# A change to a kernel

A Trainium2 kernel in raw Bass. Each change is traced through the code before it is run; then its result is given, and at the end why.

## The inputs

From the reference program:

~~~python
kernel_name = 'mk_prb_d2_jaxref_r8_1d309a'
~~~

The reference program's inputs, by name, type and shape:

~~~text
L0_attn_x: float32 [4, 512, 128]
L0_attn_gamma: float32 [128]
L0_attn_w_qkv: float32 [128, 3072]
L0_attn_temperature: float32 [16, 1, 1]
L0_attn_w_out: float32 [1024, 128]
L0_ffn_gate_w: float32 [64, 128]
L0_ffn_gate_bias: float32 [64]
L0_ffn_Wg: float32 [64, 88, 128]
L0_ffn_Wu: float32 [64, 88, 128]
L0_ffn_Wd: float32 [64, 128, 88]
L0_ffn_Sg: float32 [176, 128]
L0_ffn_Su: float32 [176, 128]
L0_ffn_Sd: float32 [128, 176]
L1_attn_enc_q: float32 [8, 128, 16]
L1_attn_enc_v: float32 [8, 128, 16]
L1_attn_metric_w1: float32 [128, 64]
L1_attn_metric_b1: float32 [64]
L1_attn_metric_w2: float32 [64, 128]
L1_attn_metric_b2: float32 [128]
L1_attn_base_metric: float32 [8, 16]
L1_attn_hebb_U: float32 [8, 16, 4]
L1_attn_hebb_V: float32 [8, 4, 16]
L1_attn_decoder: float32 [128, 128]
L1_ffn_fast_b: float32 [16, 16]
L1_ffn_w_fc: float32 [512, 128]
L1_ffn_w_proj: float32 [128, 512]
L1_ffn_u: float32 [512, 16]
L1_ffn_v: float32 [16, 128]
L1_ffn_gate: float32 []
~~~

## The kernel

This version passes the check below. Parts that the changes do not touch are left out, as marked.

~~~python
import numpy as np
import concourse.bass as bass
from concourse import mybir
from contextlib import ExitStack
F = mybir.dt.float32
FR = mybir.dt.float32r
BF = mybir.dt.bfloat16
ALU = mybir.AluOpType
ACT = mybir.ActivationFunctionType
AX = mybir.AxisListType.X
B, T, C = 4, 512, 128
NT = T // 128
HQ, DH = 16, 64
NE, NI = 64, 88
NF = 46
NR = 44
NH, HD = 8, 16
WIN, KTOP = 64, 32
PADK = WIN - 1
TQ = 16
WK = PADK + TQ
GT = 4
NG = T // (TQ * GT)
FAR = float(2.0 ** 59)
MAGIC = 12582912.0
TAKEN = -1.0
OUTSIDE = -1.0e30
SEL = 11
LAG = 3
# ... lines 30 to 41 stand in the diff
def constants():
    c = np.zeros((128, NCONST), np.float32)
    p = np.arange(128)
    def put(name, v):
        a, w = CONST[name]
        c[:v.shape[0], a:a + w] = v
# ... lines 48 to 50 left out
    put("tri", np.repeat(((j < i) * 1.0).reshape(1, 64), 128, 0))
    put("neglo", (p[:, None] % 32 >= 16) * -1.0)
    put("ones", np.ones((128, 128)))
    t = np.arange(TQ)
    put("e16", (t[:, None] == p[None, :] % TQ) * 1.0)
# ... lines 56 to 62 stand in the diff
    s = np.zeros((128, SEL, 128), np.float32)
    f = np.arange(SEL * 128).reshape(SEL, 128)
    for a in range(4):
        for e in range(16):
            hit = (f // NI == e) * 1.0
# ... lines 68 to 70 left out
def program(nc, d, out):
    ctx = ExitStack()
    with ctx:
        def sb(name, shape, dt=F):
            return ctx.enter_context(nc.sbuf_tensor(name, shape, dt))
# ... lines 76 to 80 left out
        queue = {k: [] for k in ("pe", "dve", "act", "pool", "sp")}
# ... lines 82 to 85 left out
        def put(eng, fn, waits, signal):
            need = []
            for name, value in waits:
                if seen[eng].get(name, 0) < value:
                    seen[eng][name] = value
                    need.append((name, value))
            queue[eng].append((need, fn, signal))
        def engine(eng):
            def emit(fn, *waits, signal=True):
                if not signal:
                    put(eng, fn, waits, None)
                    return None
                count[eng] += 1
                put(eng, fn, waits, (eng, 1))
                return eng, count[eng]
            return emit
        PE, DVE, SC, PO = engine("pe"), engine("dve"), engine("act"), engine("pool")
        loads = {}
        def DMA(name, dst, src, *waits):
            sem(name)
            loads[name] = loads.get(name, 0) + 16
            put("sp", lambda e: e.dma_start(dst, src), waits, (name, 16))
            return name, loads[name]
        def mm(dst, lhsT, rhs, *waits, start=True, stop=True, signal=False, loose=False):
            return PE(lambda e: e.matmul(dst, lhsT, rhs, start=start, stop=stop, skip_group_check=loose),
                      *waits, signal=signal)
        def tr(dst, src, ident, *waits, signal=False):
            return PE(lambda e: e.transpose(dst, src, ident), *waits, signal=signal)
        def tt(emit, dst, a, b, op, *waits):
            return emit(lambda e: e.tensor_tensor(dst, a, b, op), *waits)
        def ts(emit, dst, a, s1, s2, op0, op1, *waits):
            if op1 is None:
                return emit(lambda e: e.tensor_scalar(dst, a, s1, None, op0), *waits)
            return emit(lambda e: e.tensor_scalar(dst, a, s1, s2, op0, op1), *waits)
        def stt(dst, a, s, b, op0, op1, *waits, acc=None):
            return DVE(lambda e: e.scalar_tensor_tensor(dst, a, s, b, op0, op1, accum_out=acc), *waits)
        def act(dst, src, f, *waits, bias=0.0, scale=1.0, acc=None):
            return SC(lambda e: e.activation(dst, src, f, bias=bias, scale=scale, accum_out=acc), *waits)
        def copy(emit, dst, src, *waits):
            return emit(lambda e: e.tensor_copy(dst, src), *waits)
        def rcp(dst, src, *waits):
            return DVE(lambda e: e.reciprocal(dst, src), *waits)
        class Bank:
            def __init__(self, name):
                self.t = ctx.enter_context(nc.psum_tensor(name, [128, 512], F))
                self.free = []
        bG0, bG1, bU0, bU1, bR, bA, X0, X1 = [Bank(f"bank{i}") for i in range(8)]
        bG, bU = [bG0, bG1], [bU0, bU1]
        cst = sb("cst", [128, NCONST])
        def K(name, rows=128):
            a, w = CONST[name]
            return cst[0:rows, a:a + w]
        ident = K("ident")
        bd = K("bd")
        sel = sb("sel", [128, SEL * 128], FR)
        e16 = sb("e16", [TQ, 128], BF)
        band = sb("band", [TQ, WK], BF)
# ... lines 143 to 146 left out
        wqk = sb("wqk", [128, 2 * HQ * DH])
        wvT = sb("wvT", [128, 8, 128])
        wout = sb("wout", [128, 8, 128])
        gateT = sb("gateT", [128, NE])
        gbias = sb("gbias", [128, NE])
        tsc = sb("tsc", [128, 8])
        gs = sb("gs", [128, 1])
        encq = sb("encq", [128, 128])
        encv = sb("encv", [128, 128])
        w1 = sb("w1", [128, 64])
        b1 = sb("b1", [64, 1])
        w2 = sb("w2", [64, 128])
        mb = sb("mb", [128, 3])
        hbu = sb("hbu", [32, 2, 128])
        HB = sb("HB", [128, 128])
        dec = sb("dec", [128, 128])
        fbT = sb("fbT", [16, 16])
        vv = sb("vv", [16, 128])
        uT = sb("uT", [16, 512])
        gt = sb("gt", [16, 1])
        lr = sb("lr", [16, 128])
        WfT = sb("WfT", [128, 512])
        WpT = sb("WpT", [128, 4, 128])
        bsc = sb("bsc", [128, 2, 8])
        xs = sb("xs", [128, B * NT, 128])
        xHs = [sb(f"xH{i}", [128, T], FR) for i in range(2)]
        xLs = [sb(f"xL{i}", [128, T], FR) for i in range(2)]
        RW = [sb(f"RW{i}", [128, T], FR) for i in range(2)]
        xTs = [sb(f"xT{i}", [128, T]) for i in range(2)]
        HT = sb("HT", [128, T], FR)
        S = [sb(f"S{i}", [128, T]) for i in range(RING)]
        st = sb("st", [128, NT, 6])
        mv = sb("mv", [128, NT, 2])
        lnvs = [sb(f"lnv{i}", [128, 5, NT]) for i in range(2)]
        xn = sb("xn", [128, NT, 128])
        Gss = [sb(f"Gs{i}", [128, 128]) for i in range(2)]
        PR = sb("PR", [128, 1024])
        GWk = sb("GWk", [128, 1024])
        rk = sb("rk", [128, 512])
        rq = sb("rq", [128, 6, 8])
        z = sb("z", [128, 512])
        Rm = PR
        Ms = sb("Ms", [128, 128])
        sc = sb("sc", [128, NT * NE])
        sfc = sb("sfc", [128, NT * NE])
        wk8 = sb("wk8", [128, NT * NE])
        t1 = GWk
        m8r = sb("m8r", [128, NT, 8])
        rsum = sb("rsum", [128, 2, NT])
        rw2 = sb("rw2", [128, NT, 128])
# ... lines 197 to 203 stand in the diff
        kp = sb("kp", [128, PADK + T])
        ksq = sb("ksq", [128, PADK + T])
        mk2 = sb("mk2", [128, PADK + T])
        met = sb("met", [128, 16])
        hb = sb("hb", [64, 1])
        nmbd = sb("nmbd", [128, 128])
        nm79 = sb("nm79", [128, WK])
        hf = sb("hf", [128, T])
        hg = sb("hg", [128, T])
# ... lines 213 to 219 stand in the diff
        sm = [sb(f"sm{i}", [128, 3, GT]) for i in range(2)]
        wT = [sb(f"wT{i}", [128, GT * 128]) for i in range(2)]
        vw = [sb(f"vw{i}", [WK, GT, 128]) for i in range(2)]
        vd = nc.dram_tensor("vscratch", [B, PADK + T, 128], F, kind="Internal").ap()
        def flat(t):
            return t[:, :, :].rearrange("p a b -> p (a b)")
        lx = {}
# ... lines 227 to 230 left out
        l_c = DMA("ld_c", cst[:, :], d["consts"])
        DMA("ld_g", gateT[:, :], d["gateT"])
        l_g = DMA("ld_g", gbias[:, :], d["gbias"].to_broadcast([128, NE]))
        lw, at = [], 0
        def load_w(n):
            at = sum(CHUNKS[:n])
# ... lines 237 to 287 left out
        def setup1():
            def ternary(w3, scale, n, pieces, *waits):
                a = DVE(lambda e: e.tensor_reduce(scale[:, 0:pieces], w3, AX, ALU.add,
                                                  apply_absolute_value=True), *waits)
# ... lines 292 to 294 left out
                tmp = z[:, :].rearrange("p (a c) -> p a c", c=n1)
# ... lines 296 to 303 left out
                return r
            z_free = list(free["z"])
            a = ternary(rr[0][:, :].rearrange("p (a c) -> p a c", a=4), bsc[:, 0, :], 128, 4, l_b)
            z_free.append(a)
            yield
# ... lines 309 to 329 stand in the diff
            X0.free = [c2]
# ... lines 331 to 351 stand in the diff
            return n
        def route(b):
# ... lines 354 to 378 stand in the diff
                p = mm(X0.t[:, 0:128], xn[:, i, :], xn[:, i, :], l, *X0.free, start=(i == 0), stop=(i == NT - 1),
                       signal=(i == NT - 1))
            free["xn"] = [p]
            s3 = sfc[:, :].rearrange("p (i e) -> p i e", i=NT)
            a = tt(DVE, s3, sc[:, :].rearrange("p (i e) -> p i e", i=NT),
# ... lines 384 to 389 left out
            def tmp(k, w):
                at = 256 * k if k < 2 else 384 + 64 * k
# ... lines 392 to 433 left out
            free["sc"] = [m]
            for i in range(NT):
                w = wk8[:, NE * i:NE * i + NE].rearrange("p (a e) -> p a e", e=16)
                for k in range(2):
                    m = ts(DVE, rw2[:, i, :].rearrange("p (a k e) -> p a k e", k=2, e=16)[:, :, k, :], w,
# ... lines 439 to 468 stand in the diff
                p = mm(X0.t[:, k:k + 1], PR[:, 128 * k:128 * k + 128], K("ones")[:, 0:1], a, *X0.free,
                       signal=(k == 7))
# ... lines 471 to 490 stand in the diff
                s, k = h % 2, h // 2
                p = mm(X0.t[64 * s:64 * s + 64, DH * k:DH * k + DH], wqk[:, DH * h:DH * h + DH],
                       GWk[:, DH * h:DH * h + DH], c, *X0.free, signal=(h == HQ - 1))
            free["GWk"] = [p]
            z3 = z[:, :].rearrange("p (a e) -> p a e", e=DH)
# ... lines 496 to 536 stand in the diff
                        ALU.mult, ALU.add, p)
            X0.free = [a]
            attended[b] = a
            yield
        def experts():
# ... lines 542 to 548 left out
            def project(bank, n, at):
                b, w = n // NF, n % WRING
                hi, lo = Whi[w][:, at:at + 128], Wlo[w][:, at:at + 128]
                xH, xL = xHs[b % 2], xLs[b % 2]
# ... lines 553 to 557 left out
            for n in range(total + LAG):
# ... lines 559 to 577 left out
                if 0 <= m < total and m % NF < NR:
                    b1, i = m // NF, m % NF
# ... lines 580 to 589 left out
                if m >= 0:
                    i = m % NF
                    p = mm(bA.t[:, :], WdT[:, i, :], S[m % RING][:, :], t_h[m], *(bA.free if i == 0 else []),
                           start=(i == 0), stop=(i == NF - 1), signal=True)
                    free["S"][m % RING] = [p]
                    if i == NF - 1:
                        c = act(mo[:, :], bA.t[:, :], ACT.Copy, p, *free["mo"])
# ... lines 597 to 731 stand in the diff
                yield
            chosen = {}
            def choose(g):
                s = g % 2
                ed = Ed[(g // 2) % 2][:, GT * s:GT * s + GT, :]
                wk, w8, sums = Wk[s], m8[s], sm[s]
                lv = DMA(f"ld_v{s}", vw[s][:, :, :], vd_window(b, g * GT * TQ), vs, *free["vw"][s])
                last = [near[g // 2], *free["Wk"][s]]
                for r in range(KTOP // 8):
                    src = ed if r == 0 else wk
                    for i in range(GT):
                        a = DVE(lambda q, i=i, src=src, w8=w8: q.max(w8[:, i, :], src[:, i, :]), *last)
                    for i in range(GT):
                        c = DVE(lambda q, i=i, src=src, wk=wk, w8=w8: q.match_replace(
                            wk[:, i, :], w8[:, i, :], src[:, i, :], TAKEN), a)
                    last = [c]
                    yield
                for i in range(GT):
                    a = stt(wk[:, i, :], wk[:, i, :], TAKEN, ed[:, i, :], ALU.is_equal, ALU.mult, c,
                            acc=sums[:, 0, i:i + 1])
                if s == 1:
                    free["Ed"][(g // 2) % 2] = [a]
                c = ts(DVE, sums[:, 1, :], sums[:, 0, :], 1e-8, None, ALU.add, None, a)
                c = rcp(sums[:, 2, :], sums[:, 1, :], c)
                for i in range(GT):
                    c2 = ts(PO, wk[:, i, :], wk[:, i, :], sums[:, 2, i:i + 1], 1.0, ALU.mult, ALU.mult, c)
# ... lines 758 to 781 stand in the diff
                a = tt(PO, cT[:, t0:t0 + GT * TQ].rearrange("p (a t) -> p a t", a=GT), w4[:, :, 0, :], w4[:, :, 1, :],
                       ALU.add, a, hq, *free["cT"])
                free["wT"][s] = [a]
                lastc[:] = [a]
# ... lines 786 to 793 stand in the diff
            while work or live:
                live += work.pop(tick, [])
                live = [q for q in live if next(q, 0) is None]
                tick += 1
                yield
            free["mk2"] = lastp
            free["ksq"] = lastp
            a = tt(DVE, cT[:, :], cT[:, :], hf[:, :], ALU.add, *lastc)
            free["hf"] = [a]
            a = tt(DVE, cT[:, :], cT[:, :], kp[:, PADK:], ALU.mult, a)
# ... lines 804 to 815 stand in the diff
            live = list(gens)
            while live:
                live = [q for q in live if next(q, 0) is None]
                yield
        def vd_window(b, t0):
            rows = vd[b, t0:t0 + WK, :]
# ... lines 822 to 864 stand in the diff
                for s, v in waits:
                    eng.wait_ge(sems[s], v)
                ins = fn(eng)
                if signal is not None:
                    ins.then_inc(sems[signal[0]], signal[1])
        block = ctx.enter_context(nc.Block())
        @block.sync
        def _(eng):
# ... lines 873 to 877 left out
        def _(eng):
            run(eng, "pe")
        @block.vector
        def _(eng):
            run(eng, "dve")
        @block.scalar
        def _(eng):
# ... lines 885 to 943 left out
~~~

## The check

Each version is built for the chip and then run in the instruction-level simulator with its race detector on. The run must end, and the outputs must be finite and agree with the reference within bounds. A version can fail by a data race, a semaphore race, a deadlock, NaN or inf, wrong values, a read of memory that it has not written, or a refusal by the build. The simulator fills memory that was never written with NaN and refuses most reads of bytes that still belong to an earlier tile. The race detector takes semaphore waits and drains, with what follows from them, as order. Queue order serves between TensorE's matmuls and transposes, except in the row-tile case below; on another engine it does not order a compute instruction's write after an earlier compute instruction's read, whatever the distance. It also counts as data races, when nothing orders them, two engines on one PSUM bank and 32-partition quadrant, reads included; two matmuls from different row tiles of one tiling mode into one bank and quadrant; and two Pool instructions in which different Q7 cores both read or both write the same 16 partitions, the cores being counted from each operand's start partition. A wait on an engine's compute instruction covers its earlier compute instructions. Most reads of SBUF or PSUM bytes last written under another tensor's name are refused, padding included.

## Change 1, to the kernel above

~~~diff
--- before.py
+++ after.py
@@ -30,12 +30,14 @@
 RING = 5
 WRING = 3
 CHUNKS = [2, 4, 8, 16, 16]
-STEPS = [45, 130, 130, 115]
+STEPS = [60, 60, 60, 50]
+WINDOW_STEPS = 85
+POINTS = 4 * NF - 8
 counted = []
 CONST = {}
 _at = 0
 for _n, _w in (("ident", 128), ("bd", 128), ("tri", 64), ("neglo", 1), ("ones", 128), ("e16", 128),
-               ("band", WK), ("eps5", 1), ("eps8", 1)):
+               ("band", WK), ("eps8", 1)):
     CONST[_n] = (_at, _w)
     _at += _w
 NCONST = _at
@@ -56,7 +58,6 @@
     k = np.arange(WK)
     inside = (k[None] >= t[:, None]) & (k[None] <= t[:, None] + PADK)
     put("band", np.where(k[None] == t[:, None] + PADK, FAR, np.where(inside, 0.0, -FAR)))
-    put("eps5", np.full((128, 1), 1e-5))
     put("eps8", np.full((128, 1), 1e-8))
     return c
 def selectors():
@@ -197,7 +198,7 @@
         mo = sb("mo", [128, T])
         st1 = sb("st1", [128, NT, 6])
         mv1 = sb("mv1", [128, NT, 2])
-        ln1 = sb("ln1", [128, 5, NT])
+        ln1 = sb("ln1", [128, 3, NT])
         yn = mo[:, :].rearrange("p (a c) -> p a c", a=NT)
         vt = yn
         yT = sb("yT", [128, T])
@@ -213,7 +214,7 @@
         cT = hg
         rr = [sb(f"rr{i}", [128, T]) for i in range(2)]
         Qb = [r[:, :].rearrange("p (a c) -> p a c", a=GT) for r in rr]
-        Qs = sb("Qs", [128, GT, 128])
+        Qs = [sb(f"Qs{i}", [128, GT, 128]) for i in range(2)]
         Ed = [sb(f"Ed{i}", [128, 2 * GT, WK]) for i in range(2)]
         Wk = [sb(f"Wk{i}", [128, GT, WK]) for i in range(2)]
         m8 = [sb(f"m8{i}", [128, GT, 8]) for i in range(2)]
@@ -309,21 +310,21 @@
             p = mm(X0.t[0:16, 0:128], fbT[:, :], vv[:, :], l_b, *X0.free, signal=True)
             c = ts(DVE, lr[:, :], X0.t[0:16, 0:128], gt[:, 0:1], None, ALU.mult, None, p)
             for k in range(4):
-                mm(X1.t[:, 128 * k:128 * k + 128], rr[0][:, 128 * k:128 * k + 128], ident, a, *X1.free,
+                mm(X0.t[:, 128 * k:128 * k + 128], rr[0][:, 128 * k:128 * k + 128], ident, a, c, *X0.free,
                    start=True, stop=False)
-                p = mm(X1.t[:, 128 * k:128 * k + 128], lr[:, :], uT[:, 128 * k:128 * k + 128], c,
+                p = mm(X0.t[:, 128 * k:128 * k + 128], lr[:, :], uT[:, 128 * k:128 * k + 128], c,
                        start=False, stop=True, signal=(k == 3))
-            c = act(WfT[:, :], X1.t[:, :], ACT.Copy, p)
-            X1.free = [c]
+            c = act(WfT[:, :], X0.t[:, :], ACT.Copy, p)
+            X0.free = [c]
             free["rr"][0] = [p]
             yield
             a = ternary(rr[1][:, :].rearrange("p (a c) -> p a c", a=1), bsc[:, 1, :], 512, 1, l_b)
             free["z"] = [a]
             for k in range(4):
-                p = tr(X1.t[:, 128 * k:128 * k + 128], rr[1][:, 128 * k:128 * k + 128], ident, a, *X1.free,
+                p = tr(X0.t[:, 128 * k:128 * k + 128], rr[1][:, 128 * k:128 * k + 128], ident, a, *X0.free,
                        signal=(k == 3))
-            c = act(WpT[:, :, :], X1.t[:, :].rearrange("p (a c) -> p a c", a=4), ACT.Copy, p)
-            X1.free = [c]
+            c = act(WpT[:, :, :], X0.t[:, :].rearrange("p (a c) -> p a c", a=4), ACT.Copy, p)
+            X0.free = [c]
             free["rr"][1] = [p]
             p = mm(X0.t[:, 0:128], hbu[:, 0, :], hbu[:, 1, :], c, *X0.free, signal=True)
             c2 = act(HB[:, :], X0.t[:, 0:128], ACT.Copy, p)
@@ -331,21 +332,21 @@
             t = stt(mb[:, 2:3], mb[:, 0:1], 0.1, mb[:, 1:2], ALU.mult, ALU.add, l_b)
             ready["second"] = [c2, t]
             yield
-        def layernorm(x, stats, agg, s, y, waits, extra, root):
+        def rsqrt(y, v, tmp, *waits):
+            r = act(y, v, ACT.Ln, *waits)
+            r = act(y, y, ACT.Exp, r, scale=-0.5)
+            yield
+            t = stt(tmp, y, -0.5, y, ALU.mult, ALU.mult, r)
+            t = tt(DVE, tmp, tmp, v, ALU.mult, t)
+            return stt(y, tmp, 1.5, y, ALU.add, ALU.mult, t)
+        def layernorm(x, stats, agg, s, y, waits, extra):
             for i in range(NT):
                 a = DVE(lambda e, i=i: e.bn_stats(stats[:, i, :], x[:, i, :]), *waits)
             for i in range(NT):
-                a2 = DVE(lambda e, i=i: e.bn_aggr(agg[:, i, :], stats[:, i, :]), a)
-            yield
-            if root:
-                act(s[:, 0, :], agg[:, :, 1], ACT.Sqrt, a2, l_c, bias=K("eps5"))
-                r = act(s[:, 2, :], agg[:, :, 1], ACT.Sqrt, scale=float(C))
-                yield
-                q = rcp(s[:, 1, :], s[:, 0, :], r)
-            else:
-                r = act(s[:, 0, :], agg[:, :, 1], ACT.Ln, a2, l_c, bias=K("eps5"))
-                q = act(s[:, 1, :], s[:, 0, :], ACT.Exp, r, scale=-0.5)
-                yield
+                a = DVE(lambda e, i=i: e.bn_aggr(agg[:, i, :], stats[:, i, :]), a)
+            a = ts(DVE, s[:, 0, :], agg[:, :, 1], 1e-5, None, ALU.add, None, a)
+            yield
+            q = yield from rsqrt(s[:, 1, :], s[:, 0, :], s[:, 2, :], a)
             for i in range(NT):
                 n = ts(DVE, y[:, i, :], x[:, i, :], agg[:, i, 0:1], s[:, 1, i:i + 1], ALU.subtract, ALU.mult,
                        q, *extra)
@@ -354,25 +355,27 @@
             x = xs[:, NT * b:NT * b + NT, :]
             xTb, xH, xL, lnv, Gs = xTs[b % 2], xHs[b % 2], xLs[b % 2], lnvs[b % 2], Gss[b % 2]
             RWb = RW[b % 2]
-            n = yield from layernorm(x, st, mv, lnv, xn, [lx[b]], free["xn"], True)
-            a = tt(DVE, lnv[:, 3, :], lnv[:, 2, :], lnv[:, 1, :], ALU.mult, n)
-            a = ts(DVE, lnv[:, 3, :], lnv[:, 3, :], 1e-12, None, ALU.max, None, a)
-            rn = rcp(lnv[:, 4, :], lnv[:, 3, :], a)
+            n = yield from layernorm(x, st, mv, lnv, xn, [lx[b]], free["xn"])
+            a = stt(lnv[:, 3, :], mv[:, :, 1], float(C), lnv[:, 1, :], ALU.mult, ALU.mult, n)
+            a = tt(DVE, lnv[:, 3, :], lnv[:, 3, :], lnv[:, 1, :], ALU.mult, a)
+            a = ts(DVE, lnv[:, 3, :], lnv[:, 3, :], 1e-24, None, ALU.max, None, a)
             for i in range(NT):
                 p = tr(X0.t[:, 128 * i:128 * i + 128], xn[:, i, :], ident, n, *X0.free, signal=(i == NT - 1))
-            yield
+            rn = yield from rsqrt(lnv[:, 4, :], lnv[:, 3, :], lnv[:, 2, :], a)
             c = act(xTb[:, :], X0.t[:, :], ACT.Copy, p, *free["xT"][b % 2])
             X0.free = [c]
-            h = act(xH[:, :], xTb[:, :], ACT.Copy, c)
+            h = act(xH[:, :], xTb[:, :], ACT.Copy, c, *free["xH"][b % 2])
             xready[b] = tt(PO, xL[:, :], xTb[:, :], xH[:, :].bitcast(F), ALU.subtract, h)
             for i in range(NT):
-                l = ts(DVE, xn[:, i, :], xn[:, i, :], lnv[:, 4, i:i + 1], None, ALU.mult, None, rn, p)
-            for i in range(NT):
-                p = mm(X1.t[:, NE * i:NE * i + NE], xTb[:, 128 * i:128 * i + 128], gateT[:, :], c, l_g, *X1.free,
+                l = ts(PO, xn[:, i, :], xn[:, i, :], lnv[:, 4, i:i + 1], 1.0, ALU.mult, ALU.mult, rn, p)
+            yield
+            for i in range(NT):
+                p = mm(X0.t[:, NE * i:NE * i + NE], xTb[:, 128 * i:128 * i + 128], gateT[:, :], c, l_g, *X0.free,
                        signal=(i == NT - 1))
             yield
-            e = act(sc[:, :], X1.t[:, 0:NT * NE], ACT.Exp, p, *free["sc"], scale=-1.0)
-            X1.free = [e]
+            e = act(sc[:, :], X0.t[:, 0:NT * NE], ACT.Exp, p, *free["sc"], scale=-1.0)
+            X0.free = [e]
+            yield
             a = ts(DVE, sc[:, :], sc[:, :], 1.0, None, ALU.add, None, e)
             a = rcp(sc[:, :], sc[:, :], a)
             for i in range(NT):
@@ -439,30 +442,31 @@
                            rsum[:, 1, i:i + 1], 2.5, ALU.mult, ALU.mult, a, *free["rw2"])
             yield
             for i in range(NT):
-                p = tr(X1.t[:, 128 * i:128 * i + 128], rw2[:, i, :], ident, m, *X1.free, signal=(i == NT - 1))
+                p = tr(X0.t[:, 128 * i:128 * i + 128], rw2[:, i, :], ident, m, *X0.free, signal=(i == NT - 1))
             free["rw2"] = [p]
             yield
-            h = act(HT[:, :], X1.t[:, :], ACT.Copy, p, *free["HT"])
-            m = stt(RWb[:, :], HT[:, :].bitcast(F), K("neglo"), X1.t[:, :], ALU.mult, ALU.add, h, *free["RW"][b % 2])
-            X1.free = [m]
+            h = act(HT[:, :], X0.t[:, :], ACT.Copy, p, *free["HT"])
+            m = stt(RWb[:, :], HT[:, :].bitcast(F), K("neglo"), X0.t[:, :], ALU.mult, ALU.add, h, *free["RW"][b % 2])
+            X0.free = [m]
             free["HT"] = [m]
             rwready[b] = m
             yield
         def attend(b):
             x = xs[:, NT * b:NT * b + NT, :]
             xTb, lnv, Gs, g = xTs[b % 2], lnvs[b % 2], Gss[b % 2], gready[b]
-            gw = [X0, X1]
             for k in range(2):
                 h = slice(512 * k, 512 * k + 512)
-                p = mm(gw[k].t[:, :], Gs[:, :], wqk[:, h], g, ready["wqk"], *gw[k].free, signal=True)
-                a = tt(DVE, PR[:, h], gw[k].t[:, :], wqk[:, h], ALU.mult, p, *free["PR"])
-                gw[k].free = [a]
+                p = mm(X0.t[:, :], Gs[:, :], wqk[:, h], g, ready["wqk"], *X0.free, signal=True)
+                yield
+                a = tt(DVE, PR[:, h], X0.t[:, :], wqk[:, h], ALU.mult, p, *free["PR"])
+                X0.free = [a]
                 yield
             for k in range(2):
                 h = slice(512 * k, 512 * k + 512)
-                p = mm(gw[k].t[:, :], Gs[:, :], wqk[:, 1024 + 512 * k:1536 + 512 * k], *gw[k].free, signal=True)
-                c = act(GWk[:, h], gw[k].t[:, :], ACT.Copy, p, *free["GWk"])
-                gw[k].free = [c]
+                p = mm(X0.t[:, :], Gs[:, :], wqk[:, 1024 + 512 * k:1536 + 512 * k], *X0.free, signal=True)
+                yield
+                c = act(GWk[:, h], X0.t[:, :], ACT.Copy, p, *free["GWk"])
+                X0.free = [c]
                 yield
             free["Gs"][b % 2] = [p]
             for k in range(8):
@@ -471,20 +475,24 @@
             yield
             r1 = ts(DVE, rq[:, 0, :], X0.t[:, 0:8], 1e-24, None, ALU.max, None, p, *free["rq"])
             X0.free = [r1]
-            a = tt(DVE, PR[:, :], GWk[:, :], wqk[:, 1024:2048], ALU.mult, c, p)
+            a = tt(PO, PR[:, :], GWk[:, :], wqk[:, 1024:2048], ALU.mult, c, p)
+            yield
             v = PR[:, :].rearrange("p (a s e) -> p a s e", s=2, e=DH)
             for s in range(2):
-                p = mm(X1.t[64 * s:64 * s + 64, :].rearrange("p (a e) -> p a e", e=DH), K("ones")[:, 0:64],
-                       v[:, :, s, :], a, *X1.free, signal=(s == 1))
+                p = mm(X0.t[64 * s:64 * s + 64, :].rearrange("p (a e) -> p a e", e=DH), K("ones")[:, 0:64],
+                       v[:, :, s, :], a, *X0.free, signal=(s == 1))
             free["PR"] = [p]
             yield
-            r = ts(DVE, rk[:, :], X1.t[:, :], 1e-24, None, ALU.max, None, p)
-            X1.free = [r]
-            act(rq[:, 1, :], rq[:, 0, :], ACT.Sqrt, r1)
-            r = act(rk[:, :], rk[:, :], ACT.Sqrt, r)
-            yield
-            r1 = rcp(rq[:, 2, :], rq[:, 1, :], r)
-            rkt = rcp(rk[:, :], rk[:, :], r)
+            r = ts(DVE, rk[:, :], X0.t[:, :], 1e-24, None, ALU.max, None, p)
+            X0.free = [r]
+            k0, kt = PR[:, 0:512], PR[:, 512:1024]
+            e = act(k0, rk[:, :], ACT.Ln, r, p)
+            e = act(k0, k0, ACT.Exp, e, scale=-0.5)
+            r1 = yield from rsqrt(rq[:, 2, :], rq[:, 0, :], rq[:, 1, :], r1)
+            a = tt(PO, kt, k0, k0, ALU.mult, e)
+            a = tt(PO, kt, kt, rk[:, :], ALU.mult, a)
+            a = ts(PO, kt, kt, -0.5, 1.5, ALU.mult, ALU.add, a)
+            rkt = tt(PO, rk[:, :], k0, kt, ALU.mult, a)
             rqt = tt(DVE, rq[:, 3, :], rq[:, 2, :], tsc[:, :], ALU.mult, r1, ready["tsc"])
             yield
             for h in range(HQ):
@@ -496,41 +504,44 @@
             def wide(v):
                 return v.unsqueeze(2).to_broadcast([128, 8, DH])
             yield
+            yield
             a = tt(DVE, z[:, :], X0.t[:, :], rk[:, :], ALU.mult, p, rkt, *free["z"])
             X0.free = [a]
-            a = tt(DVE, z3, z3, wide(rq[:, 3, :]), ALU.mult, a, rqt)
+            a = tt(PO, z3, z3, wide(rq[:, 3, :]), ALU.mult, a, rqt)
+            yield
             m = DVE(lambda e: e.tensor_reduce(rq[:, 4, :], z3, AX, ALU.max), a)
-            a = tt(DVE, z3, z3, wide(rq[:, 4, :]), ALU.subtract, m)
+            a = tt(PO, z3, z3, wide(rq[:, 4, :]), ALU.subtract, m)
             yield
             a = act(z[:, :], z[:, :], ACT.Exp, a)
             yield
             m = DVE(lambda e: e.tensor_reduce(rq[:, 5, :], z3, AX, ALU.add), a)
             m = rcp(rq[:, 0, :], rq[:, 5, :], m)
-            a = tt(DVE, z3, z3, wide(rq[:, 0, :]), ALU.mult, m)
+            a = tt(PO, z3, z3, wide(rq[:, 0, :]), ALU.mult, m)
             free["rq"] = [a]
             yield
-            for h in range(HQ):
-                s, k = h % 2, h // 2
-                bank = (X0, X1)[k // 4]
-                p = mm(bank.t[64 * s:64 * s + 64, 128 * (k % 4):128 * (k % 4) + 128],
-                       z3[64 * s:64 * s + 64, k, :], wout[64 * s:64 * s + 64, k, :], a, *bank.free,
-                       signal=(h % 8 == 7))
-                if h % 8 == 7:
-                    c = act(Rm[:, 512 * (k // 4):512 * (k // 4) + 512], bank.t[:, :], ACT.Copy, p, *free["PR"])
-                    bank.free = [c]
-                    yield
+            for k in range(2):
+                for h in range(8 * k, 8 * k + 8):
+                    s, i = h % 2, h // 2
+                    p = mm(X0.t[64 * s:64 * s + 64, 128 * (i % 4):128 * (i % 4) + 128],
+                           z3[64 * s:64 * s + 64, i, :], wout[64 * s:64 * s + 64, i, :], a, *X0.free,
+                           signal=(h % 8 == 7))
+                yield
+                c = act(Rm[:, 512 * k:512 * k + 512], X0.t[:, :], ACT.Copy, p, rkt)
+                X0.free = [c]
+                yield
             free["z"] = [p]
-            yield
             for k in range(8):
-                p = mm(X1.t[:, 0:128], wvT[:, k, :], Rm[:, 128 * k:128 * k + 128], c, *X1.free,
+                p = mm(X0.t[:, 0:128], wvT[:, k, :], Rm[:, 128 * k:128 * k + 128], c, *X0.free,
                        start=(k == 0), stop=(k == 7), signal=(k == 7))
             free["PR"] = [p]
             yield
-            a = ts(DVE, Ms[:, :], X1.t[:, 0:128], gs[:, 0:1], None, ALU.mult, None, p, ready["gs"])
-            X1.free = [a]
+            a = ts(DVE, Ms[:, :], X0.t[:, 0:128], gs[:, 0:1], None, ALU.mult, None, p, ready["gs"])
+            X0.free = [a]
+            yield
             for i in range(NT):
                 p = mm(X0.t[:, 128 * i:128 * i + 128], xTb[:, 128 * i:128 * i + 128], Ms[:, :], a, *X0.free,
                        signal=(i == NT - 1))
+            free["xT"][b % 2] = [p]
             yield
             for i in range(NT):
                 a = stt(x[:, i, :], X0.t[:, 128 * i:128 * i + 128], lnv[:, 4, i:i + 1], x[:, i, :],
@@ -597,135 +608,141 @@
                         bA.free = [c]
                         moready[m // NF] = c
                 yield n
-        def second(b):
+        def dense(b):
+            x = xs[:, NT * b:NT * b + NT, :]
+            while b not in yready:
+                yield
+            for i in range(NT):
+                r = PR[:, 512 * (i % 2):512 * (i % 2) + 512]
+                for k in range(4):
+                    p = mm(X0.t[:, 128 * k:128 * k + 128], WfT[:, 128 * k:128 * k + 128],
+                           yT[:, 128 * i:128 * i + 128], *yready[b], *X0.free, signal=(k == 3))
+                yield
+                a = act(r, X0.t[:, :], ACT.Relu, p, *free["PR"])
+                X0.free = [a]
+                a = tt(PO, r, r, r, ALU.mult, a)
+                yield
+                for k in range(4):
+                    p = mm(X0.t[:, 0:128], r[:, 128 * k:128 * k + 128], WpT[:, k, :], a, *X0.free,
+                           start=(k == 0), stop=(k == 3), signal=(k == 3))
+                free["PR"] = [p]
+                yield
+                a = tt(DVE, x[:, i, :], x[:, i, :], X0.t[:, 0:128], ALU.add, p)
+                X0.free = [a]
+                yield
+            free["yT"].append(p)
+            densed[b] = a
+        def second(b, main, bd_, bg):
             x = xs[:, NT * b:NT * b + NT, :]
             xf = x.rearrange("p a c -> p (a c)")
-            for i in range(NT):
-                p = tr(X0.t[:, 128 * i:128 * i + 128], mo[:, 128 * i:128 * i + 128], ident, moready[b], *X0.free,
+            while b not in moready:
+                yield
+            for i in range(NT):
+                p = tr(main.t[:, 128 * i:128 * i + 128], mo[:, 128 * i:128 * i + 128], ident, moready[b], *main.free,
                        signal=(i == NT - 1))
             yield
-            a = tt(DVE, xf, xf, X0.t[:, :], ALU.add, p, attended[b])
-            X0.free = [a]
-            n = yield from layernorm(x, st1, mv1, ln1, yn, [a], [p], True)
-            for i in range(NT):
-                p = tr(X1.t[:, 128 * i:128 * i + 128], yn[:, i, :], ident, n, *X1.free, signal=(i == NT - 1))
-            yield
-            y = act(yT[:, :], X1.t[:, :], ACT.Copy, p, *free["yT"])
-            X1.free = [y]
-            yield
-            pq = mm(X0.t[:, :], encq[:, :], yT[:, :], y, *ready["second"], *X0.free, signal=True)
-            for i in range(NT):
-                pv = mm(X1.t[:, 128 * i:128 * i + 128], yT[:, 128 * i:128 * i + 128], encv[:, :], *X1.free,
+            a = tt(DVE, xf, xf, main.t[:, :], ALU.add, p, attended[b])
+            main.free = [a]
+            n = yield from layernorm(x, st1, mv1, ln1, yn, [a], [p])
+            yield
+            for i in range(NT):
+                p = tr(main.t[:, 128 * i:128 * i + 128], yn[:, i, :], ident, n, *main.free, signal=(i == NT - 1))
+            yield
+            y = act(yT[:, :], main.t[:, :], ACT.Copy, p, *free["yT"])
+            main.free = [y]
+            yready[b] = [y, n, *ready["second"]]
+            yield
+            pq = mm(main.t[:, :], encq[:, :], yT[:, :], *yready[b], *main.free, signal=True)
+            yield
+            kq = act(kp[:, PADK:], main.t[:, :], ACT.Relu, pq, *free["kp"], acc=met[:, 0:1])
+            main.free = [kq]
+            a = DVE(lambda e: e.tensor_reduce(met[:, 1:2], kp[:, PADK::8], AX, ALU.add), kq)
+            a = ts(DVE, met[:, 2:3], met[:, 0:1], 1.0 / T, None, ALU.mult, None, kq)
+            a = stt(met[:, 3:4], met[:, 1:2], 0.5 / (T // 8), met[:, 2:3], ALU.mult, ALU.add, a)
+            kpad = copy(PO, kp[:, 0:PADK], kp[:, PADK:PADK + 1].to_broadcast([128, PADK]), kq)
+            yield
+            for i in range(NT):
+                pv = mm(main.t[:, 128 * i:128 * i + 128], yT[:, 128 * i:128 * i + 128], encv[:, :], *main.free,
                         signal=(i == NT - 1))
-            yield
-            kq = act(kp[:, PADK:], X0.t[:, :], ACT.Relu, pq, *free["kp"], acc=met[:, 0:1])
-            X0.free = [kq]
-            v = act(vt.rearrange("p a c -> p (a c)"), X1.t[:, :], ACT.Relu, pv)
-            X1.free = [v]
+            free["yT"] = [pv]
+            sq = act(ksq[:, :], kp[:, :], ACT.Square, kpad, *free["ksq"])
+            yield
+            v = act(vt.rearrange("p a c -> p (a c)"), main.t[:, :], ACT.Relu, pv, p)
+            main.free = [v]
             DMA(f"st_v{b}", vd[b, PADK:, :].rearrange("(i p) c -> p i c", p=128), vt[:, :, :], v)
             vs = DMA(f"st_v{b}", vd[b, 0:PADK, :].unsqueeze(0), vt[0:1, 0:1, :].to_broadcast([1, PADK, 128]))
             free["mo"] = [vs]
             yield
-            kpad = copy(DVE, kp[:, 0:PADK], kp[:, PADK:PADK + 1].to_broadcast([128, PADK]), kq)
-            a = DVE(lambda e: e.tensor_reduce(met[:, 1:2], kp[:, PADK::8], AX, ALU.add), kq)
-            a = ts(DVE, met[:, 2:3], met[:, 0:1], 1.0 / T, None, ALU.mult, None, kq)
-            a = stt(met[:, 3:4], met[:, 1:2], 0.5 / (T // 8), met[:, 2:3], ALU.mult, ALU.add, a)
-            sq = act(ksq[:, :], kp[:, :], ACT.Square, kpad, *free["ksq"])
-            yield
-            p = mm(X1.t[0:64, 0:1], w1[:, :], met[:, 3:4], a, *X1.free, signal=True)
-            yield
-            h = act(hb[:, :], X1.t[0:64, 0:1], ACT.Gelu, p, bias=b1[:, 0:1])
-            yield
-            p = mm(X1.t[:, 8:9], w2[:, :], hb[:, :], h, signal=True)
-            a = stt(met[:, 4:5], X1.t[:, 8:9], 0.1, mb[:, 2:3], ALU.mult, ALU.add, p)
-            X1.free = [a]
+            p = mm(main.t[0:64, 0:1], w1[:, :], met[:, 3:4], a, *main.free, signal=True)
+            yield
+            h = act(hb[:, :], main.t[0:64, 0:1], ACT.Gelu, p, bias=b1[:, 0:1])
+            yield
+            p = mm(main.t[:, 8:9], w2[:, :], hb[:, :], h, signal=True)
+            yield
+            a = stt(met[:, 4:5], main.t[:, 8:9], 0.1, mb[:, 2:3], ALU.mult, ALU.add, p)
+            main.free = [a]
             a = stt(met[:, 5:6], met[:, 4:5], -1.0, met[:, 4:5], ALU.mult, ALU.min, a)
-            tok = {}
-            def softplus(a):
-                e = act(met[:, 6:7], met[:, 5:6], ACT.Exp, a)
-                yield
-                a = ts(DVE, met[:, 7:8], met[:, 6:7], 1.0, None, ALU.add, None, e)
-                e = act(met[:, 8:9], met[:, 7:8], ACT.Ln, a)
-                a = ts(DVE, met[:, 9:10], met[:, 7:8], -1.0, None, ALU.add, None, a)
-                f0 = ts(DVE, met[:, 10:11], met[:, 9:10], 0.0, None, ALU.is_equal, None, a)
-                a = tt(DVE, met[:, 9:10], met[:, 9:10], met[:, 10:11], ALU.add, f0)
-                a = rcp(met[:, 11:12], met[:, 9:10], a)
-                yield
-                f1 = tt(DVE, met[:, 12:13], met[:, 8:9], met[:, 10:11], ALU.add, e, a)
-                f1 = tt(DVE, met[:, 12:13], met[:, 12:13], met[:, 6:7], ALU.mult, f1)
-                a = tt(DVE, met[:, 13:14], met[:, 12:13], met[:, 11:12], ALU.mult, f1)
-                a = stt(met[:, 14:15], met[:, 4:5], 0.0, met[:, 13:14], ALU.max, ALU.add, a)
-                a = ts(DVE, met[:, 15:16], met[:, 14:15], -1.0, None, ALU.mult, None, a)
-                yield
-                tok["m2"] = ts(DVE, mk2[:, :], kp[:, :], met[:, 14:15], 2.0, ALU.mult, ALU.mult, a, kpad,
-                               *free["mk2"])
-                ts(DVE, nmbd[:, :], bd, met[:, 15:16], None, ALU.mult, None)
-                tok["nb"] = ts(DVE, nm79[:, :], K("ones")[:, 0:WK], met[:, 15:16], None, ALU.mult, None)
-                yield
-            def dense():
-                for k in range(4):
-                    w = rr[k % 2]
-                    p = mm(X0.t[:, :], WfT[:, 128 * k:128 * k + 128], yT[:, :], *X0.free, signal=True)
-                    yield
-                    r = act(w[:, :], X0.t[:, :], ACT.Relu, p, *free["rr"][k % 2])
-                    X0.free = [r]
-                    r = tt(PO, w[:, :], w[:, :], w[:, :], ALU.mult, r)
-                    yield
-                    for i in range(NT):
-                        p = mm(X1.t[:, 128 * i:128 * i + 128], w[:, 128 * i:128 * i + 128], WpT[:, k, :], r,
-                               *(X1.free if k == 0 else []), start=(k == 0 and i == 0), stop=(k == 3), loose=True,
-                               signal=(i == NT - 1))
-                    free["rr"][k % 2] = [p]
-                    yield
-                free["yT"] = [p]
-                a = tt(DVE, xf, xf, X1.t[:, :], ALU.add, p)
-                X1.free = [a]
-                tok["dense"] = a
-                p = mm(X0.t[:, :], bd, ksq[:, PADK:], sq, *X0.free, signal=True)
-                yield
-                g = ts(DVE, hg[:, :], X0.t[:, :], float(np.float32(0.2)) ** 2, 0.1, ALU.is_gt, ALU.mult, p, *free["hg"])
-                a = ts(DVE, hf[:, :], X0.t[:, :], 1e-12, None, ALU.max, None, *free["hf"])
-                X0.free = [a]
-                a = act(hf[:, :], hf[:, :], ACT.Ln, a)
-                a = act(hf[:, :], hf[:, :], ACT.Exp, a, scale=-0.5)
-                p = mm(X1.t[:, :], HB[:, :], kp[:, PADK:], *X1.free, signal=True)
-                yield
-                a = tt(DVE, hg[:, :], hg[:, :], hf[:, :], ALU.mult, a, g)
-                tok["hq"] = tt(DVE, hf[:, :], hg[:, :], X1.t[:, :], ALU.mult, p, a)
-                X1.free = [tok["hq"]]
-                yield
-            for _ in together(softplus(a), dense()):
-                yield
-            m2, nb, hq = tok["m2"], tok["nb"], tok["hq"]
+            p = mm(main.t[:, :], bd, ksq[:, PADK:], sq, *main.free, signal=True)
+            yield
+            g = ts(DVE, hg[:, :], main.t[:, :], float(np.float32(0.2)) ** 2, 0.1, ALU.is_gt, ALU.mult, p, *free["hg"])
+            h = ts(DVE, hf[:, :], main.t[:, :], 1e-24, None, ALU.max, None, *free["hf"])
+            main.free = [h]
+            e = act(met[:, 6:7], met[:, 5:6], ACT.Exp, a)
+            h = act(hf[:, :], hf[:, :], ACT.Ln, h)
+            h = act(hf[:, :], hf[:, :], ACT.Exp, h, scale=-0.5)
+            a = ts(DVE, met[:, 7:8], met[:, 6:7], 1.0, None, ALU.add, None, e)
+            e = act(met[:, 8:9], met[:, 7:8], ACT.Ln, a)
+            p = mm(main.t[:, :], HB[:, :], kp[:, PADK:], *main.free, signal=True)
+            a = ts(DVE, met[:, 9:10], met[:, 7:8], -1.0, None, ALU.add, None, a)
+            f0 = ts(DVE, met[:, 10:11], met[:, 9:10], 0.0, None, ALU.is_equal, None, a)
+            a = tt(DVE, met[:, 9:10], met[:, 9:10], met[:, 10:11], ALU.add, f0)
+            a = rcp(met[:, 11:12], met[:, 9:10], a)
+            yield
+            f1 = tt(DVE, met[:, 12:13], met[:, 8:9], met[:, 10:11], ALU.add, e, a)
+            f1 = tt(DVE, met[:, 12:13], met[:, 12:13], met[:, 6:7], ALU.mult, f1)
+            a = tt(DVE, met[:, 13:14], met[:, 12:13], met[:, 11:12], ALU.mult, f1)
+            a = stt(met[:, 14:15], met[:, 4:5], 0.0, met[:, 13:14], ALU.max, ALU.add, a)
+            a = ts(DVE, met[:, 15:16], met[:, 14:15], -1.0, None, ALU.mult, None, a)
+            m2 = ts(DVE, mk2[:, :], kp[:, :], met[:, 14:15], 2.0, ALU.mult, ALU.mult, a, kpad, *free["mk2"])
+            ts(DVE, nmbd[:, :], bd, met[:, 15:16], None, ALU.mult, None)
+            nb = ts(DVE, nm79[:, :], K("ones")[:, 0:WK], met[:, 15:16], None, ALU.mult, None)
+            a = tt(DVE, hg[:, :], hg[:, :], hf[:, :], ALU.mult, h, g)
+            hq = tt(DVE, hf[:, :], hg[:, :], main.t[:, :], ALU.mult, p, a)
+            main.free = [hq]
             bd4 = bd.rearrange("p (h t) -> p h t", h=NH).unsqueeze(1).to_broadcast([128, GT, NH, TQ])
             near = {}
             lastp, lastc = [], [hq]
             def distances(pair):
                 ed = Ed[pair % 2]
+                ef = flat(ed)
+                a, a2 = [None, None], [None, None]
                 for k in range(2):
                     t0 = (2 * pair + k) * GT * TQ
-                    qb = Qb[k]
-                    a = tt(PO, qb.rearrange("p a (h t) -> p a h t", h=NH),
-                           kp[:, PADK + t0:PADK + t0 + GT * TQ].rearrange("p (a t) -> p a t", a=GT).unsqueeze(2)
-                           .to_broadcast([128, GT, NH, TQ]), bd4, ALU.mult, kq, *free["rr"][k])
+                    a[k] = tt(PO, Qb[k].rearrange("p a (h t) -> p a h t", h=NH),
+                              kp[:, PADK + t0:PADK + t0 + GT * TQ].rearrange("p (a t) -> p a t", a=GT).unsqueeze(2)
+                              .to_broadcast([128, GT, NH, TQ]), bd4, ALU.mult, kq, *free["rr"][k])
                     yield
-                    a2 = act(Qs[:, :, :], qb, ACT.Square, a, *free["Qs"])
+                for k in range(2):
+                    a2[k] = act(Qs[k][:, :, :], Qb[k], ACT.Square, a[k], *free["Qs"][k])
                     yield
+                yield
+                for k in range(2):
+                    t0 = (2 * pair + k) * GT * TQ
+                    bank = bd_[k]
                     for i in range(GT):
-                        o = X0.t[:, WK * i:WK * i + WK]
+                        o = bank.t[:, WK * i:WK * i + WK]
                         w = slice(t0 + TQ * i, t0 + TQ * i + WK)
-                        mm(o, qb[:, i, :], mk2[:, w], a, m2, *X0.free, start=True, stop=False)
+                        mm(o, Qb[k][:, i, :], mk2[:, w], a[k], m2, *bank.free, start=True, stop=False)
                         mm(o, nmbd[:, :], ksq[:, w], nb, sq, start=False, stop=False)
-                        mm(o, Qs[:, i, :], nm79[:, :], a2, start=False, stop=False)
+                        mm(o, Qs[k][:, i, :], nm79[:, :], a2[k], start=False, stop=False)
                         p = mm(o, e16[:, :], band[:, :], ready["band"], start=False, stop=True, signal=(i == GT - 1))
                     free["rr"][k] = [p]
-                    free["Qs"] = [p]
+                    free["Qs"][k] = [p]
                     yield
-                    e = act(flat(ed)[:, GT * WK * k:GT * WK * (k + 1)], X0.t[:, 0:GT * WK], ACT.Relu, p,
+                    e = act(ef[:, GT * WK * k:GT * WK * (k + 1)], bank.t[:, 0:GT * WK], ACT.Relu, p,
                             *free["Ed"][pair % 2], scale=-1.0)
-                    X0.free = [e]
+                    bank.free = [e]
                 lastp[:] = [p]
-                ef = flat(ed)
                 e = act(ef, ef, ACT.Ln, e, bias=K("eps8"))
                 e = act(ef, ef, ACT.Exp, e, scale=0.5)
                 near[pair] = act(ef, ef, ACT.Exp, e, scale=-1.0)
@@ -758,24 +775,24 @@
                 chosen[g] = c2, lv
                 yield
             def gather(g):
-                s, t0 = g % 2, g * GT * TQ
+                s, t0, bank = g % 2, g * GT * TQ, bg[g % 2]
                 wk = Wk[s]
                 c2, lv = chosen[g]
                 for i in range(GT):
-                    p = tr(X1.t[0:WK, 128 * i:128 * i + 128], wk[:, i, :], ident, c2, *X1.free, signal=(i == GT - 1))
+                    p = tr(bank.t[0:WK, 128 * i:128 * i + 128], wk[:, i, :], ident, c2, *bank.free, signal=(i == GT - 1))
                 free["Wk"][s] = [p]
                 yield
-                c = act(wT[s][0:WK, :], X1.t[0:WK, :], ACT.Copy, p, *free["wT"][s])
+                c = act(wT[s][0:WK, :], bank.t[0:WK, :], ACT.Copy, p, *free["wT"][s])
                 yield
                 for i in range(GT):
-                    p = mm(X1.t[:, 128 * i:128 * i + 128], vw[s][:, i, :], wT[s][0:WK, 128 * i:128 * i + 128], c, lv,
+                    p = mm(bank.t[:, 128 * i:128 * i + 128], vw[s][:, i, :], wT[s][0:WK, 128 * i:128 * i + 128], c, lv,
                            signal=(i == GT - 1))
                 free["vw"][s] = [p]
                 yield
                 a = tt(DVE, wT[s][:, :].rearrange("p (a n) -> p a n", a=GT),
-                       X1.t[:, :].rearrange("p (a n) -> p a n", a=GT),
+                       bank.t[:, :].rearrange("p (a n) -> p a n", a=GT),
                        bd.unsqueeze(1).to_broadcast([128, GT, 128]), ALU.mult, p)
-                X1.free = [a]
+                bank.free = [a]
                 w4 = wT[s][:, :].rearrange("p (a h t) -> p a h t", a=GT, h=NH)
                 a = tt(PO, w4[:, :, 0:4, :], w4[:, :, 0:4, :], w4[:, :, 4:8, :], ALU.add, a)
                 a = tt(PO, w4[:, :, 0:2, :], w4[:, :, 0:2, :], w4[:, :, 2:4, :], ALU.add, a)
@@ -786,8 +803,8 @@
                 yield
             work = {}
             for g in range(NG):
-                work.setdefault(6 * g + 8, []).append(choose(g))
-                work.setdefault(6 * g + 8 + 5, []).append(gather(g))
+                work.setdefault(6 * g + 10, []).append(choose(g))
+                work.setdefault(6 * g + 19, []).append(gather(g))
                 if g % 2 == 0:
                     work.setdefault(6 * g, []).append(distances(g // 2))
             live, tick = [], 0
@@ -804,12 +821,14 @@
             free["kp"] = [a, *lastp]
             yield
             for i in range(NT):
-                p = mm(X0.t[:, 128 * i:128 * i + 128], cT[:, 128 * i:128 * i + 128], dec[:, :], a, *X0.free,
+                p = mm(main.t[:, 128 * i:128 * i + 128], cT[:, 128 * i:128 * i + 128], dec[:, :], a, *main.free,
                        signal=(i == NT - 1))
             free["hg"] = [p]
             yield
-            a = tt(DVE, xf, xf, X0.t[:, :], ALU.add, p, tok["dense"])
-            X0.free = [a]
+            while b not in densed:
+                yield
+            a = tt(DVE, xf, xf, main.t[:, :], ALU.add, p, densed[b])
+            main.free = [a]
             DMA("st_out", out[b].rearrange("(i p) c -> p i c", p=128), x, a)
             yield
         def together(*gens):
@@ -822,43 +841,46 @@
             return bass.AP(rows.tensor, rows.offset, [[128, WK], [TQ * 128, GT], [1, 128]])
         ready = {}
         free = {k: [] for k in ("xn", "sc", "rw2", "HT", "PR", "GWk", "rq", "z", "mo", "yT", "kp", "ksq", "mk2", "hf",
-                                "hg", "cT", "Qs")}
-        for k, n in (("xT", 2), ("xH", 2), ("RW", 2), ("Gs", 2), ("S", RING), ("W", WRING), ("rr", 2), ("Ed", 2),
+                                "hg", "cT")}
+        for k, n in (("xT", 2), ("xH", 2), ("RW", 2), ("Gs", 2), ("S", RING), ("W", WRING), ("rr", 2), ("Qs", 2), ("Ed", 2),
                      ("Wk", 2), ("wT", 2), ("vw", 2)):
             free[k] = [[] for _ in range(n)]
-        xready, rwready, gready, moready, attended = {}, {}, {}, {}, {}
-        def beside(b):
+        xready, rwready, gready, moready, attended, yready, densed = {}, {}, {}, {}, {}, {}, {}
+        def first(b):
             if b == 0:
                 yield from setup0()
             yield from attend(b)
             if b == 0:
                 yield from setup1()
-            if b > 0:
-                yield from second(b - 1)
+            else:
+                yield from dense(b - 1)
             if b + 1 < B:
                 yield from route(b + 1)
+        class Side:
+            def __init__(self, gen, begin, end, steps):
+                self.gen, self.begin, self.end, self.steps, self.done = gen, begin, end, steps, 0
+            def advance(self, at, finish):
+                while finish or self.done * (self.end - self.begin) < (at - self.begin) * self.steps:
+                    if next(self.gen, 0) is not None:
+                        break
+                    self.done += 1
         for _ in route(0):
             pass
-        side, done, points = beside(0), 0, 4 * NF - 8
-        steps = STEPS
-        now, at = 0, 0
+        sides, now, at = [], -1, 0
         for n in experts():
+            if n < B * NF and n // NF > now:
+                now, at = n // NF, 0
+                sides = [Side(first(now), 0, POINTS, STEPS[now])]
+                if now > 0:
+                    sides.append(Side(second(now - 1, X1, [X1, X1], [X1, X1]), 4 * LAG + 4, POINTS, WINDOW_STEPS))
             at += 1
-            if n // NF != now and n < B * NF and n % NF == NF - 1:
-                pass
-            if n < B * NF and n // NF > now:
-                now = n // NF
-                side, done, at = beside(now), 0, 1
-            last = n % NF == NF - 1 and at == 4 * NF
-            while done * points < at * steps[now] or last:
-                if next(side, 0) is not None:
-                    break
-                done += 1
-            if last:
-                counted.append(done)
-        for _ in side:
-            pass
-        for _ in second(B - 1):
+            for q in sides:
+                q.advance(at, False)
+            if n < B * NF and at == 4 * NF:
+                counted.append([q.done for q in sides])
+                for _ in together(*[q.gen for q in sides]):
+                    pass
+        for _ in together(dense(B - 1), second(B - 1, X1, bG, bU)):
             pass
         def run(eng, name):
             for waits, fn, signal in queue[name]:
~~~

### Trace

Step 1. Hunks in order.
- Constants: STEPS changed, WINDOW_STEPS and POINTS new, "eps5" dropped from CONST and from `constants()`.
- `ln1` goes from 5 to 3 planes. `Qs` becomes two tiles (+2048 B per partition).
- `setup1`: everything moves from X1 to X0.
- New `rsqrt`. `layernorm` uses it, and both ACT calls with `l_c, bias=K("eps5")` are gone.
- `route`: the norm comes through rsqrt, the xn scaling moves to Pool, and X1 becomes X0.
- `attend`: X0 only, with several DVE operations moved to Pool and PR used as scratch.
- `dense` is split off `second`, working on X0 and PR. `second` takes its banks as arguments. `distances`, `choose` and `gather` have new ticks.
- Driver: a `Side` class with two parallel streams, and a tail with bG/bU.

Step 2. setup1 on X0. `c` is the DVE read of X0[0:16], and the next matmul waits `a, c, *X0.free`. After that come WfT copy → X0.free=[c] → transposes → WpT copy → X0.free=[c] → hbu matmul. Each start=True in a 128-column piece clears bits only, and its accumulating partner follows at once on PE. No gap here.

Step 3. rsqrt arithmetic. y = exp(-0.5 ln v), tmp = -0.5·y·y·v, y = (tmp+1.5)·y: a right Newton step. Waits are r, t, t. With v ≥ 1e-24, y is about 1e12 and y² about 1e24, finite in fp32. The route norm is var·C·rstd², clipped at 1e-24, which equals the square of the old quantity clipped at 1e-12.

Step 4. Which waits left with layernorm? The old lines were `act(s[:, 0, :], agg[:, :, 1], ACT.Sqrt, a2, l_c, bias=K("eps5"))` and the Ln variant. Besides guarding eps5, they put the `ld_c` wait on ACT. DVE then waited `r`, `n` followed it, and PE waited `n`. So PE's read of `ident` in the first transpose was ordered after the DMA into `cst` only through that chain.

Step 5. The same chain in the new code for route(0), the first generator run.
- DVE bn_stats waits lx[0]; bn_aggr waits DVE; ts waits DVE.
- ACT Ln waits `a` (DVE); Exp waits ACT.
- DVE stt waits `r`; tt and stt wait DVE; `n` waits `q` and the empty `free["xn"]`.
- PE: `tr(X0.t[:, 128 * i:128 * i + 128], xn[:, i, :], ident, n, *X0.free, ...)` with X0.free = [] at this point.

None of these names ld_c. `ident = K("ident")` is `cst[0:128, 0:128]`, written by `l_c = DMA("ld_c", cst[:, :], d["consts"])`.

Step 6. Does something else order it? lx[0] is another DMA, on the same sp queue. The Trainium skill states that two DMAs through one engine or queue are not ordered, and that only the full completion count shows the data has landed. So lx[0] does not cover ld_c. `setup0`, where constants may be waited on, runs inside `first(0)`, after route(0) is exhausted. `ready` and `free` are created after those definitions, so no setup generator can have run before. Lines 237-287 are left out; a top-level PE, DVE or ACT instruction there waiting on l_c could restore the order, but none is printed. On the printed lines PE reads 128×128 of cst with no order against the DMA write.

Step 7. Would that show as unwritten memory or as a race? cst is 657 columns, 2628 B per partition, about 336 KB in all. By then the DVE statistics, two ACT operations with at least one table load (about 2.7 µs) and the Newton step have passed since x arrived. The bytes have most likely landed, so the unordered pair itself is what would be reported.

Step 8. Remaining places. Route with X0: the c → gate mm → e → G mm chain uses X0.free throughout. G's eviction is in lines left out, before the rw2 transposes. The Pool scaling of xn waits rn (DVE) and p (the PE read). xH and xL of b+2: `c` waits a PE transpose issued after all projections of b, and PE completes in order.

Step 9. attend. PR as k0/kt: ACT Ln waits r and p (the PE read of PR); Pool kt waits e; Rm's ACT write waits rkt, the last Pool read. rk is rewritten by Pool after waiting `a`. rq planes are 2 = y, 0 = v, 1 = tmp. The two row tiles of the wout product write partitions 0-63 and 64-127, which are separate quadrants.

Step 10. Shared X1 in second: can distances break into a gather? distances(p) uses the bank at ticks 12p+5, 12p+6 and 12p+7. gather(g) uses it at 6g+19 to 6g+22, which is 7..10 mod 12 for even g and 1..4 for odd g. At tick 7 both appear; distances entered `live` earlier, so its Relu sets bank.free before the gather's transposes wait on it. No interleaving.

Step 11. Slot reuse. choose(g) starts at 6g+10; free["Wk"] from gather(g-2) is set at 6g+7 and free["vw"] at 6g+9. chosen[g] is set at 6g+14, before 6g+19. near is set at 12p+7, before 12p+10. Ed of pair p-2 is freed at 12p-4, before the write at 12p+6. All in time, vw by one tick.

Step 12. dense against second: x is added after yready, which holds `n`; PR halves wait free["PR"]; the final add waits densed[b]. nmbd and nm79 are written behind m2's wait on lastp. Tokens always name instructions already emitted, and the `while b not in yready` and `while b not in densed` loops end because `together` drives both streams, while moready[b] is set by `experts` before `second` looks for it. No deadlock.

Step 13. Space: +2048 B for Qs, less 36 B. The total cannot be formed, as lines 143-146 are left out.

Step 14. Weighing: the one fault found is the lost ld_c wait, met at the first PE instruction of route(0) on every schedule. Everything else traced closes. Forecast: a data race on cst between the constants' DMA and the transposes' read of ident, unless a left-out line waits on l_c earlier.

Verdict before the run: it fails with a data race (chance of passing: 24 in 100).

### Result

The version failed with a data race.

~~~text
RaceCondition: Single-core race (core 0)
READ(cst) without proper synchronization with prior op WRITE(cst) that updates ld_c to 16, but this READ only waited on ld_c >= 0. The prior op is SDMA packets on HWDGE queue of SP (qSPDynamicHW) engines 0,1,2,3,4,5,6,7,8,9,10,11,12,13,14,15 (#1 on engine 0).
Prior Instruction I-53 :  SP DMACopy out=[dt.float32@cst_set:[[657, 128], [1, 657]]] in=[dt.float32@in_consts_set:[[657, 128], [1, 657]]] queue=qSPDynamicHW mode=Copy oob_is_err=True cce_op=AluOpType.bypass single_packet=False ant_dge_precooked=True  update:S[ld_c]+=16
Current Instruction I-186 :  PE Matmult wait:S[dve]>=16 out=[dt.float32@bank6_set:[[512, 128], [1, 128]]] in=[dt.float32@cst_set:[[657, 128], [1, 128]], dt.float32@xn_set:[[512, 128], [1, 128]]] start_tensor_calc=True stop_tensor_calc=True is_transpose=True tile_size=(128, 128) tile_position=(0, 0) 
~~~

## Trying a fix

Steps 4 to 6 found it: I-186 is route(0)'s first transpose into bank6, X0, waiting only dve>=16. I-53 writes cst and raises ld_c to 16; the read has ld_c >= 0. Naming l_c on that transpose restores the order, and later constant readers follow through PE.

~~~diff
--- before.py
+++ after.py
@@ -361,5 +361,5 @@
             a = ts(DVE, lnv[:, 3, :], lnv[:, 3, :], 1e-24, None, ALU.max, None, a)
             for i in range(NT):
-                p = tr(X0.t[:, 128 * i:128 * i + 128], xn[:, i, :], ident, n, *X0.free, signal=(i == NT - 1))
+                p = tr(X0.t[:, 128 * i:128 * i + 128], xn[:, i, :], ident, n, l_c, *X0.free, signal=(i == NT - 1))
             rn = yield from rsqrt(lnv[:, 4, :], lnv[:, 3, :], lnv[:, 2, :], a)
             c = act(xTb[:, :], X0.t[:, :], ACT.Copy, p, *free["xT"][b % 2])
~~~

PE waits for ld_c at 16 before it reads ident, once, since later waits are filtered by seen. The score chain passes PE to ACT to DVE before neglo is read, and eps8 and bd come later still. The load waits on nothing, so no deadlock follows, and no space is added. The risk is a second fault in the reordered streams or left-out lines, hidden because the run stopped early. Chance of passing: 77 in 100.

The patched version passed the check.

The run confirms that one PE wait on `l_c` orders the first read of `ident` and that the simulator met no second fault; the patched version was not run on a chip. It cures the fault with no surplus order: it adds a wait on `ld_c` itself to PE alone, where in `layernorm` ACT had one before, and it holds other engines only where they already waited on PE. The `ts` with 1e-5 in `layernorm` could carry the wait instead, but would hold DVE too.

## Why change 1 failed

The Trainium skill's page "DMA: Bandwidth & Descriptors" gives the rule: only the full completion count shows that a DMA's data has landed, and DMAs on one queue are not ordered. Before the change, ACT's wait in `layernorm` covered PE through DVE's `rcp` and `n`. A chip would have the same unordered read; by timing the constants have probably landed by then, which was not run.

The trace in hindsight. The forecast was right. Steps 4 to 6 decided it and hold. Recounts hold too: `cst` has 657 columns, 2628 B per partition, 336,384 B in all, and the ticks in steps 10 and 11 are right. Step 6 left open whether lines 237-287 hide a wait; the message shows that PE had none. Step 7's timing is a guess that no run shows. Steps 8 and 13 rested partly on left-out lines. The patched version, with one wait added, supports the closings of steps 8 to 12 in the simulator.

To carry over. When a change replaces an operation that read a loaded constant, check whether its DMA wait also ordered other engines' reads of the same tensor, especially the first read by an engine that has no wait of its own on that load.
